# A change to a kernel

A Trainium2 kernel in Tile for eight cores. Each change is traced through the code before it is run; then its result is given, and at the end why.

## The inputs

From the reference program:

~~~python
kernel_name = 'mk_flamingo_gated_d1_seqx_r4_629428'
~~~

The reference program's inputs, by name, type and shape, before any split over the cores:

~~~text
x: bfloat16 [32, 256, 256]
ctx_2048: bfloat16 [32, 77, 512]
g_xattn: bfloat16 [1]
g_ffn: bfloat16 [1]
L0_xattn_w_qkv: bfloat16 [768, 256]
L0_xattn_w_proj: bfloat16 [256, 256]
L0_xattn_b_proj: bfloat16 [256]
L0_ffn_router_gate: bfloat16 [256, 8]
L0_ffn_gate_w: bfloat16 [8, 256, 1024]
L0_ffn_up_w: bfloat16 [8, 256, 1024]
L0_ffn_down_w: bfloat16 [8, 1024, 256]
~~~

## The kernel

This version passes the check below.

~~~python
import concourse.bass as bass
import concourse.tile as tile
from concourse import mybir
BF = mybir.dt.bfloat16
F32 = mybir.dt.float32
I32 = mybir.dt.int32
U32 = mybir.dt.uint32
AF = mybir.ActivationFunctionType
ALU = mybir.AluOpType
AX = mybir.AxisListType
ALL = [list(range(8))]
MESH = ("core_a", "core_b", "hbm")
NB, NQ, NCX, NH = 4, 256, 77, 16
ROW = 129
CAP = 256
OOB = 1 << 20
EXPERT_CAP = 2560
CLAMPED = "DVE clamped the counts to 4..CAP when it wrote them"
FORCE_A = 0
FORCE_B = 0
FLAG = "only compared with zero"
def input_shard_spec():
    return {"x": (MESH, None, None), "ctx_2048": (MESH, None, None)}
def kernel(tc, ins, outs):
    nc = tc.nc
    x, ctx = ins["x"], ins["ctx_2048"]
    wqkv, wproj, bproj = ins["L0_xattn_w_qkv"], ins["L0_xattn_w_proj"], ins["L0_xattn_b_proj"]
    rgate, gw, uw, dw = ins["L0_ffn_router_gate"], ins["L0_ffn_gate_w"], ins["L0_ffn_up_w"], ins["L0_ffn_down_w"]
    out = outs[0]
    xd = [nc.dram_tensor(f"xd{h}", [8 * 512, ROW], I32) for h in range(2)]
    y2 = [nc.dram_tensor(f"y2{h}", [1024, 256], BF) for h in range(2)]
    from contextlib import ExitStack
    es = ExitStack()
    cs = es.enter_context(tc.tile_pool(name="cs", bufs=1))
    wk = es.enter_context(tc.tile_pool(name="wk", bufs=2))
    psm = es.enter_context(tc.tile_pool(name="psm", bufs=1, space=bass.MemoryType.PSUM))
    prs = ExitStack()
    ats = ExitStack()
    at = ats.enter_context(tc.tile_pool(name="at", bufs=1))
    aw = ats.enter_context(tc.tile_pool(name="aw", bufs=2))
    pr = prs.enter_context(tc.tile_pool(name="pr", bufs=1, side="right"))
    bigs = [psm.tile([128, 2, 512], F32, name=f"bg{i}") for i in range(2)]
    ones_ = [psm.tile([128, 512], F32, name=f"ms{i}") for i in range(4)]
    kinds = {"big": bigs, "sco": ones_[0:2], "misc": ones_[2:4], "m0": ones_[2:3], "m1": ones_[3:4]}
    turn = {k: 0 for k in kinds}
    turn["sg"] = 0
    def take(kind, tiles):
        turn[kind] += 1
        return tiles[turn[kind] % len(tiles)]
    def bigt():
        return take("big", bigs)
    def bank(kind, shape, dt):
        t = take(kind, kinds[kind])[:]
        if dt != F32:
            t = t.bitcast(dt)
        n = 1
        for d in shape[1:]:
            n *= d
        t = t[:, 0:n]
        if len(shape) == 3:
            t = t.rearrange("p (a b) -> p a b", a=shape[1])
        return t
    def misc(shape, dt):
        return bank("misc", shape, dt)
    def sco(shape, dt):
        return bank("sco", shape, dt)
    warm = cs.tile([1, 2], F32, name="warm")
    nc.vector.memset(warm[:], 0.0)
    nc.scalar.activation(warm[:], warm[:], AF.Exp)
    xb = cs.tile([128, 8, 256], BF, name="xb")
    wqn = pr.tile([128, 6, 256], BF, name="wqn")
    wpn = pr.tile([128, 2, 256], BF, name="wpn")
    cx = pr.tile([128, NB, 512], BF, name="cx")
    gb = cs.tile([1, 2], BF, name="gb")
    bp = cs.tile([1, 256], BF, name="bp")
    rg = cs.tile([128, 2, 8], BF, name="rg")
    nc.sync.dma_start(out=xb[:, 0:2], in_=x[0:1].rearrange("b (q p) c -> p (b q) c", p=128))
    nc.scalar.dma_start(out=gb[:, 0:1], in_=ins["g_xattn"][:].unsqueeze(0))
    nc.scalar.dma_start(out=gb[:, 1:2], in_=ins["g_ffn"][:].unsqueeze(0))
    nc.sync.dma_start(out=wqn[:], in_=wqkv[:, :].rearrange("(m p) c -> p m c", p=128))
    nc.sync.dma_start(out=xb[:, 2:8], in_=x[1:4].rearrange("b (q p) c -> p (b q) c", p=128))
    nc.sync.dma_start(out=cx[0:NCX], in_=ctx[:, :, :].rearrange("b s d -> s b d"))
    nc.scalar.dma_start(out=bp[:], in_=bproj[:].unsqueeze(0))
    nc.sync.dma_start(out=wpn[:], in_=wproj[:, :].rearrange("(m p) c -> p m c", p=128))
    nc.scalar.dma_start(out=rg[:], in_=rgate[:, :].rearrange("(k p) e -> p k e", p=128))
    gt = cs.tile([1, 2], F32, name="gt")
    NE = 6
    def load_expert(pool, e):
        g = pool.tile([128, 2, 1024], BF, name=f"wg{e}")
        u = pool.tile([128, 2, 1024], BF, name=f"wu{e}")
        d = pool.tile([128, 8, 256], BF, name=f"wd{e}")
        nc.sync.dma_start(out=g[:], in_=gw[e].rearrange("(k p) i -> p k i", p=128))
        nc.sync.dma_start(out=u[:], in_=uw[e].rearrange("(k p) i -> p k i", p=128))
        nc.sync.dma_start(out=d[:], in_=dw[e].rearrange("(k p) c -> p k c", p=128))
        return g, u, d
    ident = cs.tile([128, 128], BF, name="ident")
    upper = cs.tile([128, 128], BF, name="upper")
    ones = cs.tile([128, 128], BF, name="ones")
    mhalf = cs.tile([128, 8], F32, name="mhalf")
    onef = cs.tile([1, 128], F32, name="onef")
    wqT = pr.tile([128, 2, 4, 4, 32], BF, name="wqT")
    wkT = pr.tile([128, 2, 4, 4, 32], BF, name="wkT")
    nc.vector.memset(wqT[:], 0.0)
    nc.vector.memset(wkT[:], 0.0)
    nc.vector.memset(onef[:], 1.0)
    nc.gpsimd.memset(ones[:], 1.0)
    nc.gpsimd.affine_select(out=ident[:], in_=ones[:], compare_op=ALU.is_equal, fill=0.0, base=0, pattern=[[-1, 128]], channel_multiplier=1)
    nc.gpsimd.memset(mhalf[:], -0.5)
    cp = pr.tile([128, NB, 16, 32], BF, name="cp")
    Va = at.tile([128, NB, 3, 16, 17], BF, name="Va")
    V = [Va[:, b] for b in range(NB)]
    NMP = 3
    mpad = [at.tile([128, 4, 32], BF, name=f"mpad{i}") for i in range(NMP)]
    oc = cs.tile([128, 4, 1], F32, name="oc")
    x1 = cs.tile([128, 8, 256], F32, name="x1")
    xnT = pr.tile([128, 2, 1024], BF, name="xnT")
    qT = at.tile([128, 4, 1024], BF, name="qT")
    kTa = at.tile([128, NB, 4, 336], BF, name="kTa")
    kT = [kTa[:, b] for b in range(NB)]
    def pick(t, i):
        if isinstance(i, int):
            return t[:, i]
        v = t[:, bass.ds(i, 1)]
        names = "bcdef"[:len(t.shape) - 2]
        return v.rearrange("p a " + " ".join(names) + " -> p (a " + names[0] + ") " + " ".join(names[1:]))
    def tokens(t):
        return slice(t * 128, (t + 1) * 128) if isinstance(t, int) else bass.ds(t * 128, 128)
    wvT = pr.tile([128, 2, 256], BF, name="wvT")
    wpT = at.tile([128, 2, 256], BF, name="wpT")
    tg = cs.tile([128, 2], F32, name="tg")
    def norm_scales(srcs, pool, name):
        n = len(srcs)
        st = pool.tile([128, n, 6], F32, name="st" + name, bufs=1)
        mv = pool.tile([128, n, 2], F32, name="mv" + name, bufs=1)
        for i, s in enumerate(srcs):
            nc.vector.bn_stats(st[:, i], s)
        for i in range(n):
            nc.vector.bn_aggr(mv[:, i], st[:, i])
        nc.vector.tensor_scalar(mv[:, :, 1:2], mv[:, :, 1:2], 1e-5, None, ALU.add)
        nc.gpsimd.tensor_tensor(mv[:, :, 1], mv[:, :, 1], mhalf[:, 0:n], ALU.pow)
        return mv
    def weights(ms):
        for m in ms:
            pt = bank("misc" if m % 4 < 2 else "sco", [128, 2, 128], BF)
            for k in range(2):
                nc.tensor.transpose(pt[:, k], wqn[:, m, k * 128:(k + 1) * 128], ident[:])
            src = pt[:].rearrange("p k (g j d) -> p k g j d", g=2, j=4)
            if m < 2:
                for k in range(2):
                    nc.vector.tensor_scalar(wqT[:, k, 2 * m:2 * m + 2, :, 0:16], src[:, k], 0.25, None, ALU.mult)
            elif m < 4:
                for k in range(2):
                    nc.scalar.copy(wkT[:, k, 2 * (m - 2):2 * (m - 2) + 2, :, 0:16], src[:, k])
            else:
                nc.scalar.copy(wvT[:, :, (m - 4) * 128:(m - 3) * 128], pt[:])
    def weights_proj():
        for m in range(2):
            pt = misc([128, 2, 128], BF)
            for k in range(2):
                nc.tensor.transpose(pt[:, k], wpn[:, m, k * 128:(k + 1) * 128], ident[:])
            nc.scalar.copy(wpT[:, :, m * 128:(m + 1) * 128], pt[:])
    def normed(b):
        pt = bank("misc", [128, 512], BF).rearrange("p (k q n) -> p k q n", k=2, q=2)
        for qt in range(2):
            for k in range(2):
                nc.tensor.transpose(pt[:, k, qt], xns[b, qt][:, k * 128:(k + 1) * 128], ident[:])
        nc.scalar.copy(xnT[:, :, b * 256:(b + 1) * 256].rearrange("p k (q n) -> p k q n", q=2), pt)
    def prep_ctx(b):
        nc.gpsimd.tensor_copy(cp[0:NCX, b, :, 0:16], cx[0:NCX, b, 0:256].rearrange("p (h d) -> p h d", d=16))
        pt = bank("misc", [128, 4, 80], BF)
        for g in range(4):
            nc.tensor.transpose(pt[:, g, 0:NCX], cp[0:NCX, b, 4 * g:4 * g + 4].rearrange("p j d -> p (j d)"), ident[0:NCX, 0:NCX])
        nc.scalar.copy(kT[b][:, :, 256:256 + NCX], pt[:, :, 0:NCX])
        nc.gpsimd.tensor_copy(V[b][0:NCX, 2, :, 0:16], cx[0:NCX, b, 256:512].rearrange("p (h d) -> p h d", d=16))
    def prep_qk(b, w, isk, where):
        tk = slice(b * 256, (b + 1) * 256)
        for a in range(2):
            if where is bigt:
                p = bigt()[:].rearrange("p a n -> p (a n)") if a == 0 else p
                pv = p[:, a * 512:(a + 1) * 512].rearrange("p (g n) -> p g n", g=2)
            else:
                pv = sco([128, 2, 256], F32)
            for gg in range(2):
                for k in range(2):
                    nc.tensor.matmul(pv[:, gg], lhsT=w[:, k, 2 * a + gg].rearrange("p j d -> p (j d)"), rhs=xnT[:, k, tk], start=k == 0, stop=k == 1)
            if where is bigt:
                if a == 0:
                    continue
                pv, gs = p.rearrange("p (g n) -> p g n", g=4), slice(0, 4)
            else:
                gs = slice(2 * a, 2 * a + 2)
            n = gs.stop - gs.start
            if isk:
                nc.vector.tensor_tensor(kT[b][:, gs, 0:256], pv, oc[:, gs].to_broadcast([128, n, 256]), ALU.add)
            else:
                nc.scalar.copy(qT[:, gs, tk], pv)
    def prep_v(b):
        p = sco([128, 2, 256], F32)
        for qt in range(2):
            for k in range(2):
                nc.tensor.matmul(p[:, qt], lhsT=xnT[:, k, b * 256 + qt * 128:b * 256 + (qt + 1) * 128], rhs=wvT[:, k], start=k == 0, stop=k == 1)
        nc.scalar.copy(V[b][:, 0:2, :, 0:16], p[:].rearrange("p t (h d) -> p t h d", d=16))
    qas, pss, pcs = {}, {}, {}
    stage = {}
    def keys(b):
        return kT[b] if isinstance(b, int) else stage["k"]
    def s1(b, qt, u, full=False):
        t = 2 * b + qt
        tok = tokens(t)
        mp = mpad[u % NMP]
        kb = keys(b)
        qt_ = stage["q"] if full else qT[:, :, tok]
        for jp in range(2):
            ss = [sco([128, 4, NCX], F32) for _ in range(2)]
            for g in range(4):
                for jj in range(2):
                    r = slice(32 * (2 * jp + jj), 32 * (2 * jp + jj) + 32)
                    nc.tensor.matmul(ss[jj][:, g], lhsT=qt_[r, g], rhs=kb[r, g, 256:256 + NCX], start=True, stop=True)
            for jj in range(2):
                nc.vector.tensor_reduce(out=mp[:, 2 * jp + jj, 16:20], in_=ss[jj], axis=AX.X, op=ALU.max, negate=True)
            for jj in range(2 if full else 0):
                for gp in range(2):
                    sp = sco([128, 2, 256], F32)
                    r = slice(32 * (2 * jp + jj), 32 * (2 * jp + jj) + 32)
                    for gg in range(2):
                        nc.tensor.matmul(sp[:, gg], lhsT=qt_[r, 2 * gp + gg], rhs=kb[r, 2 * gp + gg, 0:256], start=True, stop=True)
                    sm = aw.tile([128, 2], BF, name="sm")
                    mg = mp[:, 2 * jp + jj, 16 + 2 * gp:18 + 2 * gp]
                    nc.vector.tensor_reduce(out=sm[:], in_=sp, axis=AX.X, op=ALU.max, negate=True)
                    nc.vector.tensor_tensor(mg, mg, sm[:], ALU.min)
            yield
        mt = bank("m1", [128, 1, 128], F32)
        nc.tensor.matmul(mt[:, 0], lhsT=mp[:].rearrange("p j d -> p (j d)"), rhs=ident[:], start=True, stop=True)
        qa = aw.tile([128, 4, 128], BF, name="qa", bufs=3)
        nc.vector.tensor_tensor(qa[:], mt.to_broadcast([128, 4, 128]), qt_, ALU.add)
        qas[u] = qa
        yield
    def s2(b, qt, u):
        kb, qa = keys(b), qas[u]
        ps = aw.tile([128, 2, 2, 2, 512], BF, name="ps")
        pc = aw.tile([128, 2, 2, 512], BF, name="pc")
        pss[u], pcs[u] = ps, pc
        for jp in range(2):
            rr = [slice(32 * (2 * jp + jj), 32 * (2 * jp + jj) + 32) for jj in range(2)]
            for gp in range(2):
                s = bigt()
                for gg in range(2):
                    for kt in range(2):
                        for jj in range(2):
                            c = (gg * 2 + kt) * 128
                            nc.tensor.matmul(s[:, jj, c:c + 128], lhsT=kb[rr[jj], 2 * gp + gg, kt * 128:(kt + 1) * 128], rhs=qa[rr[jj], 2 * gp + gg, :], start=True, stop=True)
                nc.scalar.activation(ps[:, jp, gp], s[:], AF.Exp)
                yield
            s = bigt()
            for g in range(4):
                for jj in range(2):
                    nc.tensor.matmul(s[0:NCX, jj, g * 128:(g + 1) * 128], lhsT=kb[rr[jj], g, 256:256 + NCX], rhs=qa[rr[jj], g, :], start=True, stop=True)
            nc.scalar.activation(pc[0:NCX, jp], s[0:NCX], AF.Exp)
            yield
    def s3(b, qt, u):
        t = 2 * b + qt
        vb, ps, pc = pick(Va, b), pss[u], pcs[u]
        o = bank("m0", [128, 16, 17], F32)
        for g in range(4):
            for j in range(4):
                h = 4 * g + j
                for kt in range(2):
                    c = ((g % 2) * 2 + kt) * 128
                    nc.tensor.matmul(o[:, h], lhsT=ps[:, j // 2, g // 2, j % 2, c:c + 128], rhs=vb[:, kt, h], start=kt == 0, stop=False)
                nc.tensor.matmul(o[:, h], lhsT=pc[0:NCX, j // 2, j % 2, g * 128:(g + 1) * 128], rhs=vb[0:NCX, 2, h], start=False, stop=True)
            if g == 1:
                yield
        rc = pick(rcs, 4 * qt + b)
        nc.vector.reciprocal(rc, o[:, :, 16:17])
        on = aw.tile([128, 16, 16], BF, name="on")
        nc.vector.tensor_tensor(on[:], o[:, :, 0:16], rc.to_broadcast([128, 16, 16]), ALU.mult)
        yield
        onf = on[:].rearrange("p h d -> p (h d)")
        pt = bank("m0", [128, 2, 128], BF)
        for k in range(2):
            nc.tensor.transpose(pt[:, k], onf[:, k * 128:(k + 1) * 128], ident[:])
        oT = aw.tile([128, 2, 128], BF, name="oT")
        nc.vector.tensor_copy(oT[:], pt[:])
        yield
        pp = bank("m0", [128, 256], F32)
        for k in range(2):
            nc.tensor.matmul(pp[:], lhsT=oT[:, k], rhs=wpT[:, k], start=k == 0, stop=k == 1)
        nc.vector.scalar_tensor_tensor(out=pick(x1, t), in0=pp[:], scalar=tg[:, 0:1], in1=pick(x1, t), op0=ALU.mult, op1=ALU.add)
        yield
        st, mv = pick(rst, 4 * qt + b), pick(rmv, 4 * qt + b)
        nc.vector.bn_stats(st, pick(x1, t))
        nc.vector.bn_aggr(mv, st)
        nc.vector.tensor_scalar(mv[:, 1:2], mv[:, 1:2], 1e-5, None, ALU.add)
        yield
    rcs = cs.tile([128, 8, 16, 1], F32, name="rcs")
    rst = cs.tile([128, 8, 6], F32, name="rst")
    rmv = cs.tile([128, 8, 2], F32, name="rmv")
    mall = [cs.tile([128, 4, 2, 8], BF, name=f"mall{h}") for h in range(2)]
    msum = [cs.tile([128, 4, 8], BF, name=f"msum{h}") for h in range(2)]
    dex = cs.tile([128, 4, 8], F32, name="dex")
    cnf = cs.tile([128, 2, 8], F32, name="cnf")
    pack = cs.tile([128, 9, 8], F32, name="pack")
    mx8 = [cs.tile([128, 4, 8], F32, name=f"mx{h}") for h in range(2)]
    SYNC = mybir.DependencyInfo(mybir.DependencyClass.Sync, mybir.DependencyReason.DATA)
    def scatter(done, dst, idx, src, **kw):
        i = nc.gpsimd.indirect_dma_start(out=dst[:, :], out_offset=bass.IndirectOffsetOnAxis(ap=idx, axis=0), in_=src, in_offset=None, **kw).ins
        if done is None:
            return
        for o in done:
            tc.declare_no_dep(i, o, reason="distinct rows")
        done.append(i)
    def after(inst, done):
        for o in done:
            tc.add_manual_dep(inst.ins, o.name, SYNC, reason="scattered rows")
    xdone = [[], []]
    ydone = [[], []]
    def choose(b, h, kind):
        mv = pick(rmv, 4 * h + b)
        row, mx, ma = pick(rows[h], b), pick(mx8[h], b), pick(mall[h], b)
        nc.gpsimd.tensor_tensor(mv[:, 1:2], mv[:, 1:2], mhalf[:, 0:1], ALU.pow)
        yield
        r0 = row[:, 0, 0:128].bitcast(BF)
        nc.vector.tensor_scalar(r0, pick(x1, 2 * b + h), mv[:, 0:1], mv[:, 1:2], ALU.subtract, ALU.mult)
        nc.gpsimd.tensor_copy(row[:, 1, 0:128], row[:, 0, 0:128])
        yield
        yield
        pt = bank(kind, [128, 2, 128], BF)
        for k in range(2):
            nc.tensor.transpose(pt[:, k], r0[:, k * 128:(k + 1) * 128], ident[:])
        xT = wk.tile([128, 2, 128], BF, name="xT")
        nc.vector.tensor_copy(xT[:], pt)
        yield
        yield
        lp = bank(kind, [128, 8], F32)
        for k in range(2):
            nc.tensor.matmul(lp, lhsT=xT[:, k], rhs=rg[:, k], start=k == 0, stop=k == 1)
        lg = wk.tile([128, 8], F32, name="lg")
        nc.vector.tensor_copy(lg[:], lp)
        ix = wk.tile([128, 8], U32, name="ix")
        nc.vector.max(mx, lg[:])
        nc.vector.max_index(ix[:], mx, lg[:])
        ixf = wk.tile([128, 2, 1], F32, name="ixf")
        nc.vector.tensor_copy(ixf[:, :, 0], ix[:, 0:2])
        i8 = iota8[:].rearrange("p (a e) -> p a e", a=1).to_broadcast([128, 2, 8])
        nc.vector.tensor_tensor(ma, ixf[:].to_broadcast([128, 2, 8]), i8, ALU.is_equal)
        nc.vector.tensor_tensor(pick(msum[h], b), ma[:, 0], ma[:, 1], ALU.add)
        if h:
            dd = pick(dex, b)
            nc.vector.tensor_tensor(dd, mx, mx[:, 0:1].to_broadcast([128, 8]), ALU.subtract)
            nc.gpsimd.tensor_tensor(dd, ebase[:], dd, ALU.pow)
        yield
    def route(h, done):
        pos = bank("m1", [128, 5, 8], F32)
        for b in range(5):
            if b < 4:
                nc.tensor.matmul(pos[:, b], lhsT=upper[:], rhs=msum[h][:, b], start=True, stop=b == 0)
            for i in range(b):
                nc.tensor.matmul(pos[:, b], lhsT=ones[:], rhs=msum[h][:, i], start=b == 4 and i == 0, stop=i == b - 1)
        pb = wk.tile([128, 4, 1, 8], F32, name="pb")
        i512 = iota512[:].rearrange("p (a e) -> p a e", a=1).to_broadcast([128, 4, 8])
        nc.vector.tensor_tensor(pb[:, :, 0], pos[:, 0:4], i512, ALU.add)
        cf = wk.tile([1, 16], F32, name="cf")
        nc.vector.tensor_copy(cnf[:, h], pos[:, 4])
        nc.vector.tensor_scalar(cf[:, 0:8], pos[0:1, 4], 8.0, float(CAP), ALU.max, ALU.min)
        nc.vector.tensor_scalar(cf[:, 8:16], pos[0:1, 4], 128.0, 252.0, ALU.is_gt, ALU.mult)
        sl = wk.tile([128, 4, 2, 8], F32, name="sl")
        nc.vector.tensor_tensor(sl[:], mall[h][:], pb[:].to_broadcast([128, 4, 2, 8]), ALU.mult)
        of = wk.tile([128, 8], F32, name="of")
        nc.vector.tensor_reduce(out=of[:].rearrange("p (a b) -> p a b", a=4), in_=sl[:], axis=AX.X, op=ALU.add)
        oi = wk.tile([128, 8], U32, name="oi")
        nc.vector.tensor_copy(oi[:], of[:])
        nc.vector.tensor_scalar(cf[:, 8:16], cf[:, 8:16], 4.0, None, ALU.add)
        nc.vector.tensor_copy(cnti[h][:, 0:16], cf[:, 0:16])
        def send(b):
            for k in range(2):
                scatter(done, xd[h], oi[:, 2 * b + k:2 * b + k + 1], rows[h][:, b, k])
        if h == 0:
            for b in range(4):
                send(b)
            yield
            yield from gates(h)
            yield
        else:
            yield
            yield from gates(h)
            yield
            yield from gather(send)
    cnti = [cs.tile([1, 16], I32, name=f"cnti{h}") for h in range(2)]
    wts = [cs.tile([128, 4, 2], F32, name=f"wts{h}") for h in range(2)]
    def gates(h):
        d = dex
        if h == 0:
            d = wk.tile([128, 4, 8], F32, name="d")
            nc.vector.tensor_tensor(d[:], mx8[h][:], mx8[h][:, :, 0:1].to_broadcast([128, 4, 8]), ALU.subtract)
            nc.scalar.activation(d[:], d[:], AF.Exp)
        z = wk.tile([128, 4, 1], F32, name="z")
        nc.vector.tensor_reduce(out=z[:, :, 0], in_=d[:], axis=AX.X, op=ALU.add)
        nc.vector.tensor_scalar(z[:], z[:], 1e-9, 1.0, ALU.mult, ALU.add)
        nc.vector.tensor_tensor(z[:], z[:], d[:, :, 1:2], ALU.add)
        nc.vector.reciprocal(z[:], z[:])
        ga = wk.tile([128, 4, 2, 1], F32, name="ga")
        nc.vector.tensor_tensor(ga[:, :, :, 0], d[:, :, 0:2], z[:].to_broadcast([128, 4, 2]), ALU.mult)
        nc.vector.tensor_scalar(wts[h][:], ga[:, :, :, 0], tg[:, 1:2], None, ALU.mult)
        yield
        ge = wk.tile([128, 4, 2, 8], F32, name="ge")
        nc.vector.tensor_tensor(ge[:], mall[h][:], ga[:].to_broadcast([128, 4, 2, 8]), ALU.mult)
        pk = pack[:, 0:8].rearrange("p (b q) e -> p b q e", q=2)
        nc.vector.tensor_tensor(pk[:, :, h], ge[:, :, 0], ge[:, :, 1], ALU.add)
    gup = [(bigs[0][:, 0], bigs[0][:, 1]), (bigs[1][:, 0], bigs[1][:, 1]), (ones_[0][:], ones_[1][:])]
    turn["gu"] = 0
    items = [(h, e) for h in range(2) for e in range(8)]
    reg = {}
    def counts(h):
        _, npe = nc.values_load_multi_w_load_instructions(cnti[h][0:1, 0:16], engines=[mybir.EngineType.PE], min_val=4, max_val=CAP, skip_runtime_bounds_check_because=CLAMPED)
        _, nact = nc.values_load_multi_w_load_instructions(cnti[h][0:1, 0:8], engines=[mybir.EngineType.Activation], min_val=4, max_val=CAP, skip_runtime_bounds_check_because=CLAMPED)
        reg[h] = npe, nact
    def fetch(i):
        h, e = items[i]
        xr = wk.tile([128, 2, ROW], I32, name="xr", bufs=6)
        ld = nc.sync.dma_start(out=xr[:], in_=xd[h][e * 512:e * 512 + CAP, :].rearrange("(c p) w -> p c w", p=128))
        after(ld, xdone[h])
        xrs[i] = xr
    def turned(i):
        pt = ones_[3][:].bitcast(BF)[:, 0:512].rearrange("p (k n) -> p k n", k=2)
        for c in range(2):
            xrb = xrs[i][:, c, 0:128].bitcast(BF)
            for k in range(2):
                nc.tensor.transpose(pt[:, k, c * 128:(c + 1) * 128], xrb[:, k * 128:(k + 1) * 128], ident[:])
        xT = wk.tile([128, 2, CAP], BF, name="xeT", bufs=2)
        nc.scalar.copy(xT[:], pt)
        xTs[i] = xT
    def gate_up(i, ip):
        h, e = items[i]
        if ip == 0:
            npe, nact = reg[h]
            r = nc.tensor.shape_register((e % 4) * 2), nc.tensor.shape_register((e % 4) * 2 + 1), nc.scalar.shape_register(e % 4)
            nc.tensor.move_shape([r[0], r[1]], [[(1, npe[e])], [(1, npe[8 + e])]])
            nc.scalar.move_shape([r[2]], [[(1, nact[e]), (CAP, 2)]])
            regs[i] = r
            hTs[i] = wk.tile([128, 8, CAP], BF, name="hT")
        r0, r1, ra = regs[i]
        turn["gu"] += 1
        q = turn["gu"] % 3
        xT, hT = xTs[i], hTs[i]
        for s in range(2):
            p = gup[q][s]
            w = W[e][s]
            for ii in range(2):
                ic = 2 * ip + ii
                for k in range(2):
                    o, xx = p[:, ii * CAP:(ii + 1) * CAP], xT[:, k]
                    o, xx = o.shape_from_register(r0), xx.shape_from_register(r0)
                    nc.tensor.matmul(o, lhsT=w[:, k, ic * 128:(ic + 1) * 128], rhs=xx, start=k == 0, stop=k == 1)
        sg = take("sg", sgs)
        nc.scalar.activation(sg[:].shape_from_register(ra), gup[q][0].rearrange("p (a n) -> p a n", a=2).shape_from_register(ra), AF.Silu)
        nc.vector.tensor_tensor(hT[:, 2 * ip:2 * ip + 2], sg[:], gup[q][1].rearrange("p (a n) -> p a n", a=2), ALU.mult)
    def down(i):
        h, e = items[i]
        r1, hT = regs[i][1], hTs[i]
        yp = ones_[2][:].rearrange("p (c n) -> p c n", c=2)
        for c in range(2):
            for ic in range(8):
                o, r = yp[:, c], W[e][2][:, ic]
                if c and i:
                    o, r = o.shape_from_register(r1), r.shape_from_register(r1)
                nc.tensor.matmul(o, lhsT=hT[:, ic, c * 128:(c + 1) * 128], rhs=r, start=ic == 0, stop=ic == 7)
        ys = wk.tile([128, 2, 256], BF, name="ys", bufs=4)
        nc.scalar.copy(ys[:], yp)
        for c in range(2):
            scatter(ydone[h], y2[h], xrs[i][:, c, 128:129].bitcast(U32), ys[:, c], bounds_check=1023, oob_is_err=False)
    xrs, xTs, hTs, regs = {}, {}, {}, {}
    def start_ffn():
        nc.scalar.activation(warm[:], warm[:], AF.Silu)
        counts(0)
        for i in range(2):
            fetch(i)
        turned(0)
    def step(gen):
        if gen is not None:
            next(gen, None)
    def drain(gen):
        for _ in gen:
            pass
    MANUAL = {mybir.EngineType.PE, mybir.EngineType.Activation, mybir.EngineType.DVE}
    mans = ExitStack()
    mans.enter_context(tc.manual_schedule(engines=MANUAL | {mybir.EngineType.Pool}))
    xns = {}
    def normal(b):
        mv = mvs[b]
        for qt in range(2):
            xns[b, qt] = pr.tile([128, 256], BF, name=f"xn{b}{qt}")
            nc.vector.tensor_scalar(xns[b, qt][:], xb[:, 2 * b + qt], mv[:, qt, 0:1], mv[:, qt, 1:2], ALU.subtract, ALU.mult)
    mvs = [norm_scales([xb[:, 0], xb[:, 1]], aw, "0")]
    nc.vector.tensor_reduce(out=oc[:, :, 0], in_=ident[:].rearrange("p (j d) -> p d j", d=32)[:, 16:20], axis=AX.X, op=ALU.add)
    nc.gpsimd.memset(cp[:, :, :, 16:32], 0.0)
    for g in range(4):
        nc.gpsimd.memset(cp[:, :, 4 * g:4 * g + 4, 16 + g:17 + g], 1.0)
    for b in range(NB):
        nc.gpsimd.memset(V[b][:, :, :, 16:17], 1.0)
    for i in range(NMP):
        nc.gpsimd.memset(mpad[i][:], 0.0)
    weights([0, 1])
    normal(0)
    weights([2, 3])
    normed(0)
    mvs.append(norm_scales([xb[:, 2], xb[:, 3]], aw, "1"))
    weights([4, 5])
    prep_qk(0, wqT, 0, bigt)
    mvs.append(norm_scales([xb[:, 4], xb[:, 5]], aw, "2"))
    normal(1)
    prep_qk(0, wkT, 1, bigt)
    mvs.append(norm_scales([xb[:, 6], xb[:, 7]], aw, "3"))
    n1 = s1(0, 0, 0)
    for b in range(NB):
        if b < 3:
            normed(b + 1)
        prep_v(b)
        prep_ctx(b)
        if b == 2:
            step(n1)
        if b < 3:
            prep_qk(b + 1, wqT, 0, bigt)
        if b < 2:
            normal(b + 2)
        if b < 3:
            prep_qk(b + 1, wkT, 1, bigt)
        if b >= 1:
            step(n1)
    nc.gpsimd.affine_select(out=upper[:], in_=ones[:], compare_op=ALU.is_gt, fill=0.0, base=0, pattern=[[1, 128]], channel_multiplier=-1)
    ebase = cs.tile([128, 8], F32, name="ebase")
    nc.gpsimd.memset(ebase[:], 2.718281828459045)
    iota8 = cs.tile([128, 8], F32, name="iota8")
    iota512 = cs.tile([128, 8], F32, name="iota512")
    nc.gpsimd.iota(iota8[:], pattern=[[1, 8]], base=0, channel_multiplier=0, allow_small_or_imprecise_dtypes=True)
    nc.gpsimd.iota(iota512[:], pattern=[[512, 8]], base=0, channel_multiplier=0, allow_small_or_imprecise_dtypes=True)
    blank = cs.tile([128, 2, ROW], I32, name="blank")
    nc.gpsimd.memset(blank[:], 0)
    nc.gpsimd.memset(blank[:, :, 128:129], OOB)
    rows = [cs.tile([128, 4, 2, ROW], I32, name=f"row{h}") for h in range(2)]
    for h in range(2):
        nc.gpsimd.iota(rows[h][:, :, :, 128], pattern=[[256, 4], [128, 2]], base=0, channel_multiplier=1)
    sgs = [cs.tile([128, 2, CAP], BF, name=f"sg{i}") for i in range(3)]
    for t in sgs:
        nc.gpsimd.memset(t[:], 0.0)
    W = [load_expert(cs, e) for e in range(3)]
    def blanks(h, c):
        for e in range(8):
            r = e * 512 + c * CAP
            nc.sync.dma_start(out=xd[h][r:r + CAP, :].rearrange("(c p) w -> p c w", p=128), in_=blank[:])
    blanks(0, 0)
    blanks(1, 0)
    W += [load_expert(cs, e) for e in range(3, NE)]
    units = [(b, h) for h in range(2) for b in range(NB)]
    mans.close()
    mans.enter_context(tc.manual_schedule(engines=MANUAL))
    queue = []
    def pump():
        while queue:
            try:
                next(queue[0])
                return
            except StopIteration:
                queue.pop(0)
    prev = last = None
    for u in range(8):
        if u == 1:
            prs.close()
            wl = es.enter_context(tc.tile_pool(name="wl", bufs=1, side="right", reuse_waits="tile"))
            W += [load_expert(wl, e) for e in range(NE, 8)]
            blanks(0, 1)
            blanks(1, 1)
        f = s2(*units[u], u)
        n1 = s1(*units[u + 1], u + 1) if u < 7 else None
        step(f)
        step(prev)
        step(prev)
        if u >= 2:
            queue.append(choose(*units[u - 2], "sco"))
        if u == 5:
            queue.append(route(0, xdone[0]))
        pump()
        step(n1)
        step(f)
        step(last)
        pump()
        step(f)
        step(n1)
        pump()
        if u == 0:
            nc.scalar.activation(gt[:], gb[:], AF.Tanh)
            tgp = misc([128, 2], F32)
            nc.tensor.matmul(tgp[:], lhsT=onef[:], rhs=gt[:], start=True, stop=True)
            nc.vector.tensor_copy(tg[:], tgp[:])
            tbp = misc([128, 256], F32)
            nc.tensor.matmul(tbp[:], lhsT=ones[0:1, :], rhs=bp[:], start=True, stop=True)
            tgb = cs.tile([128, 256], F32, name="tgb")
            nc.vector.tensor_scalar(tgb[:], tbp[:], tg[:, 0:1], None, ALU.mult)
            for t in range(8):
                nc.gpsimd.tensor_tensor(x1[:, t], xb[:, t], tgb[:], ALU.add)
            weights_proj()
        step(f)
        step(last)
        pump()
        step(f)
        step(n1)
        pump()
        step(f)
        step(last)
        pump()
        prev, last = last, s3(*units[u], u)
    while queue:
        pump()
    start_ffn()
    def combine(h):
        yts = []
        for i in range(4):
            yt = fw.tile([128, 2, 256], BF, name="yt", bufs=4)
            ld = nc.sync.dma_start(out=yt[:], in_=y2[h][i * 256:(i + 1) * 256, :].rearrange("(k p) c -> p k c", p=128))
            after(ld, ydone[h])
            yts.append(yt)
        for _ in range(0 if h else 4):
            yield
        with tc.collective(replica_groups=ALL, shared_outs=[every[h][i][:] for i in range(4)], sems=4) as cc:
            incs = []
            for i in range(4):
                yt = yts[i]
                a = fw.tile([128, 256], F32, name="acc")
                fin = fw.tile([128, 256], BF, name="fin", bufs=4)
                nc.vector.scalar_tensor_tensor(out=a[:], in0=yt[:, 0], scalar=wts[h][:, i, 0:1], in1=x1[:, 2 * i + h], op0=ALU.mult, op1=ALU.add)
                nc.vector.scalar_tensor_tensor(out=fin[:], in0=yt[:, 1], scalar=wts[h][:, i, 1:2], in1=a[:], op0=ALU.mult, op1=ALU.add)
                incs.append(cc.remote_dma_broadcast_einops(every[h][i][:], fin[:], remote_sem=cc.sems[i], repeat="R p f -> S p R f"))
                yield
            for i in range(4):
                cc.wait_inc(cc.sems[i], incs[i], acquire=[every[h][i][:]])
        for i in range(4):
            nc.sync.dma_start(out=out[:, h * 128:(h + 1) * 128, :].rearrange("(r i) p c -> p r i c", i=4)[:, :, i], in_=every[h][i][:])
        yield
    EVERY = [mybir.EngineType.PE, mybir.EngineType.Activation, mybir.EngineType.DVE, mybir.EngineType.Pool, mybir.EngineType.SP]
    fa = cs.tile([128, 1], F32, name="fa")
    fi = [cs.tile([1, 1], I32, name=f"fi{i}") for i in range(2)]
    def flag(i):
        shared[i] = nc.values_load(fi[i][0:1, 0:1], engines=EVERY, min_val=0, max_val=1, skip_runtime_bounds_check_because=FLAG)
    def overflowed():
        fm = wk.tile([128, 1], F32, name="fm", bufs=1)
        nc.vector.tensor_reduce(out=fm[:], in_=rcs[:].rearrange("p u h o -> p (u h o)"), axis=AX.X, op=ALU.min)
        fb = wk.tile([128, 1], BF, name="fb", bufs=1)
        nc.vector.tensor_scalar(fb[:], fm[:], 1e-30, None, ALU.is_lt)
        yield
        p = bank("m1", [128, 1], F32)
        nc.tensor.matmul(p, lhsT=ones[:], rhs=fb[:], start=True, stop=True)
        nc.vector.tensor_copy(fa[:], p)
        nc.vector.tensor_scalar(fi[0][:], p[0:1], 1.0, None, ALU.min)
        yield
        flag(0)
        yield
    def attend_again():
        with tc.If(shared[0] > FORCE_A):
            blanks(0, 0)
            blanks(0, 1)
            for t in range(8):
                nc.gpsimd.tensor_tensor(x1[:, t], xb[:, t], tgb[:], ALU.add)
            with tc.For_i(0, NB, 1) as b:
                sg = wk.tile([128, 8, CAP], BF, name="hT")[:].rearrange("p a n -> p (a n)")
                stage["k"] = sg[:, 0:1344].rearrange("p (g n) -> p g n", g=4)
                stage["q"] = sg[:, 1344:1856].rearrange("p (g n) -> p g n", g=4)
                nc.vector.tensor_copy(stage["k"][:, :, 0:256 + NCX], pick(kTa, b)[:, :, 0:256 + NCX])
                with tc.For_i(0, 2, 1) as h:
                    nc.vector.tensor_copy(stage["q"], qT[:, :, tokens(2 * b + h)])
                    drain(s1(b, h, 0, full=True))
                    drain(s2(b, h, 0))
                    drain(s3(b, h, 0))
            for h in range(2):
                with tc.For_i(0, NB, 1) as b:
                    drain(choose(b, h, "m1"))
            drain(route(0, None))
            nc.scalar.activation(warm[:], warm[:], AF.Silu)
    def gather(send):
        nc.vector.tensor_tensor(pack[:, 8], cnf[:, 0], cnf[:, 1], ALU.add)
        gall = fw.tile([128, 8, 72], F32, name="gall", bufs=1)
        with tc.collective(replica_groups=ALL, shared_outs=[gall[:]], sems=1) as cc:
            inc = cc.remote_dma_broadcast_einops(gall[:], pack[:].rearrange("p t e -> p (t e)"), remote_sem=cc.sems[0], repeat="R p f -> S p R f")
            for b in range(4):
                send(b)
                yield
            cc.wait_inc(cc.sems[0], inc, acquire=[gall[:]])
        shared["gall"] = gall
        yield
    def exceeded():
        gall = shared["gall"]
        cg = wk.tile([128, 8], F32, name="cg", bufs=1)
        nc.vector.tensor_reduce(out=cg[:], in_=gall[:, :, 64:72].rearrange("p r e -> p e r"), axis=AX.X, op=ALU.add)
        cm = wk.tile([128, 2], F32, name="cm", bufs=1)
        nc.vector.tensor_reduce(out=cm[:, 0:1], in_=cg[:], axis=AX.X, op=ALU.max)
        nc.vector.tensor_reduce(out=cm[:, 1:2], in_=cnf[:].rearrange("p h e -> p (h e)"), axis=AX.X, op=ALU.max)
        nc.vector.scalar_tensor_tensor(out=fa[:], in0=cm[:, 0:1], scalar=float(EXPERT_CAP), in1=fa[:], op0=ALU.is_gt, op1=ALU.add)
        nc.vector.scalar_tensor_tensor(out=fa[:], in0=cm[:, 1:2], scalar=float(CAP), in1=fa[:], op0=ALU.is_gt, op1=ALU.add)
        nc.vector.tensor_scalar(fi[1][:], fa[0:1], 1.0, None, ALU.min)
    def drop():
        wide = [128, 64, 8]
        def over(t):
            return t.rearrange("p (a e) -> p a e", a=1).to_broadcast(wide)
        def temp(name, dt=F32):
            return fw.tile(wide, dt, name=name, bufs=1)
        def small(name, dt=F32):
            return fw.tile([128, 8], dt, name=name, bufs=1)
        G, M = temp("dG"), temp("dM", BF)
        nc.vector.tensor_copy(G[:].rearrange("p (r t) e -> p r (t e)", r=8), shared["gall"][:, :, 0:64])
        T, bit, cand, add = small("dT", I32), small("dbit", I32), small("dcand", I32), small("dadd", I32)
        cnt, bitf = small("dcnt"), small("dbitf")
        nc.vector.memset(T[:], 0)
        nc.vector.memset(bit[:], 1 << 29)
        def total():
            nc.tensor.matmul(ones_[3][:], lhsT=ones[:], rhs=M[:].rearrange("p a e -> p (a e)"), start=True, stop=True)
            nc.vector.tensor_reduce(out=cnt[:], in_=ones_[3][:].rearrange("p (a e) -> p e a", e=8), axis=AX.X, op=ALU.add)
        with tc.For_i(0, 30, 1):
            nc.vector.tensor_tensor(cand[:], T[:], bit[:], ALU.bitwise_or)
            nc.vector.tensor_tensor(M[:], G[:], over(cand[:].bitcast(F32)), ALU.is_ge)
            total()
            nc.vector.tensor_copy(bitf[:], bit[:])
            nc.vector.scalar_tensor_tensor(out=add[:], in0=cnt[:], scalar=EXPERT_CAP - 0.5, in1=bitf[:], op0=ALU.is_gt, op1=ALU.mult)
            nc.vector.tensor_tensor(T[:], T[:], add[:], ALU.bitwise_or)
            nc.vector.tensor_scalar(bit[:], bit[:], 1, None, ALU.logical_shift_right)
        last_ = over(T[:].bitcast(F32))
        keep, lt, a0, a1 = temp("dkeep"), temp("dlt"), temp("da0"), temp("da1")
        nc.vector.tensor_tensor(M[:], G[:], last_, ALU.is_gt)
        total()
        nc.vector.tensor_copy(keep[:], M[:])
        rem = small("drem")
        nc.vector.tensor_scalar(rem[:], cnt[:], -1.0, float(EXPERT_CAP), ALU.mult, ALU.add)
        nc.vector.tensor_tensor(M[:], G[:], last_, ALU.is_equal)
        total()
        pre = ones_[2][:]
        nc.tensor.matmul(pre, lhsT=upper[:], rhs=M[:].rearrange("p a e -> p (a e)"), start=True, stop=True)
        tile_ = ones_[3][:].rearrange("p (a e) -> p a e", e=8)
        nc.vector.tensor_copy(a0[:], tile_)
        for s in (1, 2, 4, 8, 16, 32):
            nc.vector.tensor_copy(a1[:, 0:s], a0[:, 0:s])
            nc.vector.tensor_tensor(a1[:, s:64], a0[:, s:64], a0[:, 0:64 - s], ALU.add)
            a0, a1 = a1, a0
        nc.vector.tensor_tensor(a0[:], a0[:], tile_, ALU.subtract)
        nc.vector.tensor_tensor(a0[:], a0[:], pre.rearrange("p (a e) -> p a e", e=8), ALU.add)
        nc.vector.tensor_tensor(lt[:], a0[:], over(rem[:]), ALU.is_lt)
        nc.vector.tensor_tensor(lt[:], lt[:], M[:], ALU.mult)
        nc.vector.tensor_tensor(keep[:], keep[:], lt[:], ALU.add)
        own = fw.tile([128, 4, 2, 1, 8], F32, name="down_", bufs=1)
        pid = nc.vector.partition_id()
        nc.vector.tensor_copy(own[:].rearrange("p b q o e -> p (b q o) e"), keep[:, bass.ds(pid * 8, 8), :])
        for h in range(2):
            kk = fw.tile([128, 4, 2, 8], F32, name="dkk", bufs=1)
            kw = fw.tile([128, 4, 2], F32, name="dkw", bufs=1)
            nc.vector.tensor_tensor(kk[:], mall[h][:], own[:, :, h].to_broadcast([128, 4, 2, 8]), ALU.mult)
            nc.vector.tensor_reduce(out=kw[:], in_=kk[:], axis=AX.X, op=ALU.add)
            nc.vector.tensor_tensor(wts[h][:], wts[h][:], kw[:], ALU.mult)
    def experts_again():
        with tc.If(shared[1] > FORCE_B):
            drop()
            with tc.For_i(0, 8, 1) as e:
                wgs, wus, wds = (every[1][i] for i in range(3))
                views = [t[:].rearrange("p a b -> p (a b)") for t in (wgs, wus, wds)]
                g, u = (v.rearrange("p (k i) -> p k i", k=2) for v in views[0:2])
                d = views[2].rearrange("p (k c) -> p k c", k=8)
                nc.sync.dma_start(out=g, in_=gw[bass.ds(e, 1)].rearrange("o (k p) i -> p (o k) i", p=128))
                nc.sync.dma_start(out=u, in_=uw[bass.ds(e, 1)].rearrange("o (k p) i -> p (o k) i", p=128))
                nc.sync.dma_start(out=d, in_=dw[bass.ds(e, 1)].rearrange("o (k p) c -> p (o k) c", p=128))
                for h in range(2):
                    with tc.For_i(0, 2, 1) as r:
                        xr = fw.tile([128, 2, ROW], I32, name="xr2", bufs=1)
                        nc.sync.dma_start(out=xr[:], in_=xd[h][bass.ds(e * 512 + r * CAP, CAP), :].rearrange("(c p) w -> p c w", p=128))
                        pt = ones_[3][:].bitcast(BF)[:, 0:512].rearrange("p (k n) -> p k n", k=2)
                        for c in range(2):
                            for k in range(2):
                                nc.tensor.transpose(pt[:, k, c * 128:(c + 1) * 128], xr[:, c, 0:128].bitcast(BF)[:, k * 128:(k + 1) * 128], ident[:])
                        xT = fw.tile([128, 2, CAP], BF, name="xT2", bufs=1)
                        hT = every[1][3]
                        sg = fw.tile([128, 2, CAP], BF, name="sg2", bufs=1)
                        nc.scalar.copy(xT[:], pt)
                        with tc.For_i(0, 4, 1) as ip:
                            for p, w in zip(gup[0], (g, u)):
                                for ii in range(2):
                                    ic = 2 * ip + ii
                                    for k in range(2):
                                        nc.tensor.matmul(p[:, ii * CAP:(ii + 1) * CAP], lhsT=w[:, k, bass.ds(ic * 128, 128)], rhs=xT[:, k], start=k == 0, stop=k == 1)
                            p = [t.rearrange("p (a n) -> p a n", a=2) for t in gup[0]]
                            nc.scalar.activation(sg[:], p[0], AF.Silu)
                            nc.vector.tensor_tensor(hT[:, bass.ds(2 * ip, 2)], sg[:], p[1], ALU.mult)
                        yp = ones_[2][:].rearrange("p (c n) -> p c n", c=2)
                        for c in range(2):
                            for ic in range(8):
                                nc.tensor.matmul(yp[:, c], lhsT=hT[:, ic, c * 128:(c + 1) * 128], rhs=d[:, ic], start=ic == 0, stop=ic == 7)
                        ys = fw.tile([128, 2, 256], BF, name="ys2", bufs=1)
                        nc.scalar.copy(ys[:], yp)
                        for c in range(2):
                            scatter(None, y2[h], xr[:, c, 128:129].bitcast(U32), ys[:, c], bounds_check=1023, oob_is_err=False)
    shared = {}
    def others():
        c6, c7 = choose(*units[6], "m1"), choose(*units[7], "m1")
        ov = overflowed()
        for gs in ((prev,), (prev, last), (c6, last), (last,), (c6, ov), (last, c6), (last, c6), (c7, c6, ov), (c6,), (ov,), (c7,), (c7,), (c7,), (c7,), (c7,)):
            for g in gs:
                step(g)
            yield
        attend_again()
        yield
        yield from route(1, xdone[1])
        for _ in range(3):
            yield
        exceeded()
        for _ in range(4):
            yield
        flag(1)
        yield
    extra = others()
    for i in range(16):
        if i == 8:
            counts(1)
        for ip in range(4):
            gate_up(i, ip)
            if i == 4 and ip == 1:
                ats.close()
                ev = es.enter_context(tc.tile_pool(name="ev", bufs=1, reuse_waits="tile"))
                fw = es.enter_context(tc.tile_pool(name="fw", bufs=2, reuse_waits="tile"))
                every = [[ev.tile([128, 8, 256], BF, name=f"every{h}{i}") for i in range(4)] for h in range(2)]
            if ip == 1 and i:
                down(i - 1)
            if ip == 1 and i + 2 < 16:
                fetch(i + 2)
            if ip == 2 and i + 1 < 16:
                turned(i + 1)
            step(extra)
        if i == 8:
            experts_again()
        if i == 9:
            extra = combine(0)
    down(15)
    mans.close()
    drain(combine(1))
    es.close()
~~~

## The check

Each version is built for the chip and then run in the instruction-level simulator with its race detector on. The run must end, and the outputs must be finite and agree with the reference within bounds. A version can fail by a data race, a semaphore race, a deadlock, NaN or inf, wrong values, a read of memory that it has not written, or a refusal by the build. The simulator fills memory that was never written with NaN and refuses most reads of bytes that still belong to an earlier tile. Tile gives a tile its slot at its first write; tiles of one tag take their slots in the order in which the code first writes them, while other ready work may be reordered; a deadlock over slots is found when the kernel is built. The race detector takes semaphore waits and drains, with what follows from them, as order. Queue order serves between TensorE's matmuls and transposes, except in the row-tile case below; on another engine it does not order a compute instruction's write after an earlier compute instruction's read, whatever the distance. It also counts as data races, when nothing orders them, two engines on one PSUM bank and 32-partition quadrant, reads included; two matmuls from different row tiles of one tiling mode into one bank and quadrant; and two Pool instructions in which different Q7 cores both read or both write the same 16 partitions, the cores being counted from each operand's start partition. A wait on an engine's compute instruction covers its earlier compute instructions. Most reads of SBUF or PSUM bytes last written under another tensor's name are refused, padding included.

## Change 1, to the kernel above

~~~diff
--- before.py
+++ after.py
@@ -660,7 +660,7 @@
             for t in range(8):
                 nc.gpsimd.tensor_tensor(x1[:, t], xb[:, t], tgb[:], ALU.add)
             with tc.For_i(0, NB, 1) as b:
-                sg = wk.tile([128, 8, CAP], BF, name="hT")[:].rearrange("p a n -> p (a n)")
+                sg = aw.tile([128, 2, 2, 2, 512], BF, name="ps")[:].rearrange("p a b c n -> p (a b c n)")
                 stage["k"] = sg[:, 0:1344].rearrange("p (g n) -> p g n", g=4)
                 stage["q"] = sg[:, 1344:1856].rearrange("p (g n) -> p g n", g=4)
                 nc.vector.tensor_copy(stage["k"][:, :, 0:256 + NCX], pick(kTa, b)[:, :, 0:256 + NCX])
~~~

### Trace

1. The diff has one hunk, in `attend_again`. The staging tile `sg` for keys and queries moves from pool `wk`, tag `hT` ([128, 8, 256] BF), to pool `aw`, tag `ps` ([128, 2, 2, 2, 512] BF), flattened by `p a b c n -> p (a b c n)`. The views `stage["k"]` (columns 0:1344) and `stage["q"]` (1344:1856) keep their text. Touched are the slots of tag `ps` (`bufs=2` from pool `aw`) and, by absence, the rotation of tag `hT`. No PSUM bank or semaphore is named.

2. Shape. 2·2·2·512 = 4096 elements, 8192 bytes per partition. The views end at 1856 elements, so both fit. 1344 = 4·336 and 512 = 4·128, so the two rearranges divide. The q view starts at byte 2688, which is even, as bf16 needs. The shape equals that of `ps = aw.tile([128, 2, 2, 2, 512], BF, name="ps")` in `s2`, so the tag does not grow and `aw` takes no more space.

3. Is `aw` still open when the block is traced? `others()` has fifteen tuples, each followed by a `yield`, so steps 1 to 15 are used there and step 16 calls `attend_again()`. The main loop steps `extra` four times per item: i = 0 gives steps 1-4, i = 3 gives 13-16. The call therefore falls at i = 3, ip = 3. `ats.close()` stands under `i == 4 and ip == 1`, two steps later. The pool is open.

4. Are the two `ps` slots free on entry? Units 0 to 7 made eight tiles, so those of u = 6 and u = 7 are the last holders. After u = 7, `prev` is s3 of unit 6 and `last` is s3 of unit 7. The reads of `ps` in `s3` end before its second `yield`. For unit 6 the three `step(last)` calls during u = 7 passed them. For unit 7 they come in the tuples `(prev, last)` and `(c6, last)`, which are trips 2 and 3. Both readers precede step 16 on PE, so both releases lie ahead of the block.

5. Does a cycle over slots arise inside the loops? In the b body the first write to the staging tile is `nc.vector.tensor_copy(stage["k"][...]...)`; it takes one slot and keeps it until the inner loop is done, because `s1` and `s2` read it there. In the h body `s2` asks for one `ps`, first written by `nc.scalar.activation(ps[:, jp, gp], s[:], AF.Exp)`, and `s3` reads it in the same body. Live at once: staging 1 plus ps 1 = 2, and there are two slots. `For_i` traces the body once, so h = 0 and h = 1 use the same slot. At h = 1 the rewrite of `ps` follows the back edge, which by default is a full barrier. b = 0, 1, 2 and 3 repeat this. Had another ps been live the count would be 3, but only one `s2` stands in the body. `drain` also runs `s1`, `s2` and `s3` one after another, so nothing overlaps as in the main pipeline.

6. Could the staging contents be overwritten by `s2`'s exponentials? That needs both tiles in one slot. The staging tile has later readers: `kb[rr[jj], ...]` in the `s2` matmuls, and `stage["q"]` through `qt_` in `s1`. Its release depends on all accessors, so the second tile gets the other slot.

7. Are all bytes read written under this tile's name first? The k copy writes columns 0:333 of each of the four groups; reads are 0:256 and 256:333. Columns 333:336 are never read. The q view is copied whole before `s1`. `s1` and `s2` use `keys(b)`, which returns `stage["k"]` for a loop variable. In `s3`, `pss[u]` with u = 0 is the fresh tile set by `s2`, not the staging one.

8. Legality: the copies are VectorE SBUF to SBUF at partition 0; PE reads 32-row slices at 32·j, with `qa` on the same rows. Nothing in the move alters start partitions.

9. Removed use of `hT`. hT(3) is live over the block, with `down(3)` at i = 4, ip = 1. hT(4) is written at i = 4, ip = 0 and needs the other slot, that of hT(2), whose `down(2)` ran at i = 3, ip = 1. Two live, two slots; this is the rotation of the other items.

10. Later reuse: `ev` and `fw` take over the space of `at` and `aw` with `reuse_waits="tile"`. The staging tile is accessed only inside the `If`, and the inner `ps` was already there before the change, so the new holder ends at the same block.

11. Forecast: a pass. The riskiest new access is the inner `ps` write beside live staging data, closed by the default `bufs=2` of `aw` with only one `s2` in the body. A small doubt stays over how the builder treats one tag held across a nested dynamic loop.

Verdict before the run: it passes the check (chance of passing: 89 in 100).

### Result

The version passed the check.

## Why change 1 passed

A near version deadlocked:

~~~text
concourse.bass_interp.DeadlockException: Deadlock detected!
Tile hT_2314 (needed by I-2277, BassTileConditionalBlock from kernel.py::657) is waiting for a slot of tag 'hT' (without tag= or offset=, a tile's tag is its name) of pool 'wk' (bufs=2); all of that tag's slots are held by hT_2166, hT_2266.
If the tiles on a line above must be live at the same time, raise bufs= for their tag or give some of them another tag.
Core 0, ins I-2638, InstMatmult from kernel.py::453 deadlocked waiting for instruction I-2447, InstActivation from kernel.py::258 to complete in instruction I-2638
[cut]
~~~

From that version to this one:

~~~diff
--- before.py
+++ after.py
@@ -661,5 +661,5 @@
                 nc.gpsimd.tensor_tensor(x1[:, t], xb[:, t], tgb[:], ALU.add)
             with tc.For_i(0, NB, 1) as b:
-                sg = wk.tile([128, 8, CAP], BF, name="hT")[:].rearrange("p a n -> p (a n)")
+                sg = aw.tile([128, 2, 2, 2, 512], BF, name="ps")[:].rearrange("p a b c n -> p (a b c n)")
                 stage["k"] = sg[:, 0:1344].rearrange("p (g n) -> p g n", g=4)
                 stage["q"] = sg[:, 1344:1856].rearrange("p (g n) -> p g n", g=4)
@@ -800,6 +800,4 @@
                 step(g)
             yield
-        for _ in range(1):
-            yield
         attend_again()
         yield
~~~

The place most likely to break is the slot that the conditional block needs. Here `attend_again()` runs at step 16 (i = 3, ip = 3). Its staging tile comes from `aw`, tag `ps`. The tiles of units 6 and 7 were last read in `s3`, so both slots become free. Staging takes one and the only `s2` in the body takes the other: two live, `bufs=2`.

The near version took staging from tag `hT` of `wk` and had one more `yield`, which put the block at step 17 (i = 4, ip = 0), after `gate_up(4, 0)` had made that item's `hT`. Item 3's tile still waited for `down(3)` at ip = 1, which PE's manual order puts behind the block. The message names the tag and "held by hT_2166, hT_2266", likely items 3 and 4. The block needed a third slot.

The kernel before change 1 kept the `hT` staging safe by timing: at step 16 `down(2)` was already traced, and item 4's tile came later. That kernel is the near version with only the second hunk applied, and it passes, so dropping the extra `yield` alone cures the near version; the `ps` hunk alone was not run.

The deciding rule comes from the code and the message: a tag's simultaneously live tiles must not exceed `bufs`.

On a chip. No chip run of this version is shown, and a pass in the simulator leaves that open.

The trace in hindsight. Step 5 decided it: one staging tile plus one `ps` tile in the h body equals the two slots, with step 4 showing that units 6 and 7 no longer hold them. Recounted: fifteen tuples put the block at step 16, before `ats.close()`; 4096 elements hold the 1856 used; unit 6's `s3` is stepped three times during u = 7, and unit 7's reads of `ps` end in trip 3. Step 9 counted the same `hT` rotation that deadlocked the near version, where the block stood one step later. The pass settles the doubt in step 11 about one tag held across a nested dynamic loop, for this build.

To carry over. When a tile in a conditional block borrows a tag that a pipeline rotates, or the block moves by a step, count which tiles of that tag are live at that exact step, including those whose last reader is issued after the block, and compare with `bufs`.
